# A change to a kernel

A Trainium2 kernel in raw Bass. Each change is traced through the code before it is run; then its result is given, and at the end why.

## The inputs

The reference program's inputs, by name, type and shape:

~~~text
x: float32 [4, 96, 56, 56]
L0_conv_w_qkv: float32 [144, 96]
L0_conv_w_proj: float32 [96, 48]
L0_conv_b_proj: float32 [96]
L1_conv_w_in: float32 [384, 96]
L1_conv_conv_w: float32 [192, 1, 3, 3]
L1_conv_conv_b: float32 [192]
L1_conv_x_proj_weight: float32 [8, 38, 192]
L1_conv_dt_projs_weight: float32 [8, 192, 6]
L1_conv_dt_projs_bias: float32 [8, 192]
L1_conv_A_logs: float32 [1536, 16]
L1_conv_Ds: float32 [1536]
L1_conv_ln_w: float32 [192]
L1_conv_ln_b: float32 [192]
L1_conv_w_out: float32 [96, 192]
L2_conv_w1: float32 [192, 96]
L2_conv_b1: float32 [192]
L2_conv_w2: float32 [96, 192]
L2_conv_b2: float32 [96]
L2_conv_ln_w: float32 [96]
L2_conv_ln_b: float32 [96]
L3_conv_in_proj_w: float32 [384, 96]
L3_conv_conv_w: float32 [192, 1, 3, 3]
L3_conv_conv_b: float32 [192]
L3_conv_x_proj_w: float32 [4, 38, 192]
L3_conv_dt_proj_w: float32 [4, 192, 6]
L3_conv_dt_proj_b: float32 [4, 192]
L3_conv_A_log: float32 [4, 192, 16]
L3_conv_Ds: float32 [4, 192]
L3_conv_ln_g: float32 [192]
L3_conv_ln_b: float32 [192]
L3_conv_c1_w: float32 [384, 192, 1, 1]
L3_conv_c1_b: float32 [384]
L3_conv_bn1_g: float32 [384]
L3_conv_bn1_b: float32 [384]
L3_conv_bn1_m: float32 [384]
L3_conv_bn1_v: float32 [384]
L3_conv_c2_w: float32 [384, 1, 3, 3]
L3_conv_c2_b: float32 [384]
L3_conv_bn2_g: float32 [384]
L3_conv_bn2_b: float32 [384]
L3_conv_bn2_m: float32 [384]
L3_conv_bn2_v: float32 [384]
L3_conv_c3_w: float32 [96, 384, 1, 1]
L3_conv_c3_b: float32 [96]
L3_conv_se1_w: float32 [48, 96]
L3_conv_se1_b: float32 [48]
L3_conv_se2_w: float32 [96, 48]
L3_conv_se2_b: float32 [96]
~~~

## The kernel

This version passes the check below. Parts that the changes do not touch are left out, as marked.

~~~python
from contextlib import ExitStack
import numpy as np
import concourse.bass as bass
from concourse import mybir
F32 = mybir.dt.float32
BF16 = mybir.dt.bfloat16
ALU = mybir.AluOpType
ACT = mybir.ActivationFunctionType
AX = mybir.AxisListType
H = W = 56
L = H * W
T = 448
NT = L // T
C = 96
NI = 4
# ... lines 16 to 18 left out
        self.PS = ctx.enter_context(nc.psum_tensor("PS", [128, 8, 512], F32))
# ... lines 20 to 91 left out
NG, NS = 3 * NI, 13 * NT
# ... lines 93 to 96 left out
def max_units(at):
    return range(at * 175 // NS, (at + 1) * 175 // NS)
def prep_items(at):
    return [f for f in range(PREP) if 3 * f // 2 + 1 == at]
def finish_item(at):
    if 35 <= at < 35 + 2 * NT:
        return ("scale" if (at - 35) % 2 == 0 else "add"), (at - 35) // 2
    return {9: ("out", 0), 22: ("recip", 0)}.get(at, (None, 0))
def bank7_uses():
# ... lines 106 to 120 left out
    for g in range(NG):
        b, h = divmod(g, 3)
        for at in range(NS):
# ... lines 124 to 126 left out
            m = g * NS + at - 3
            if m >= 0 and m % 13 == 12:
                last = divmod(m // 13, NT)
            what, qc = finish_item(at)
            if g and what == "add":
                use("add", g - 1, qc)
            if h == 1 and b + 1 < NI:
                for f in prep_items(at):
# ... lines 135 to 142 left out
def attention(chip, K, D, src, dst, scr):
    PS = chip.PS
    scale = float(C) ** -0.5
    B7 = bank7_uses()
    with ExitStack() as ctx:
# ... lines 148 to 183 left out
        def pe(e):
# ... lines 185 to 229 left out
            def pv(m):
                g, at = divmod(m, NS)
                qc, pi = divmod(at, 13)
                b, h = divmod(g, 3)
                if at == 0 and h == 0:
# ... lines 235 to 259 left out
            for g in range(NG):
# ... lines 261 to 265 left out
                for at in range(NS):
                    qc, pi = divmod(at, 13)
                    n = g * NS + at
                    units = list(max_units(at)) if g + 1 < NG else []
# ... lines 270 to 288 left out
                    what, fq = finish_item(at)
# ... lines 290 to 293 left out
                    if h == 1 and b + 1 < NI:
                        for f in prep_items(at):
# ... lines 296 to 304 left out
        def act(e):
# ... lines 306 to 356 left out
            for g in range(NG):
                b, h = divmod(g, 3)
                for at in range(NS):
                    pi = at % 13
                    n = g * NS + at
# ... lines 362 to 373 left out
                    if h == 1 and b + 1 < NI:
                        for f in prep_items(at):
# ... lines 376 to 381 left out
        def dve(e):
# ... lines 383 to 464 left out
            for g in range(NG):
                b, h = divmod(g, 3)
                for at in range(NS):
                    units = list(max_units(at)) if g + 1 < NG else []
                    if units:
                        maximum(g + 1, units.pop(0))
                    what, qc = finish_item(at)
# ... lines 472 to 475 left out
                    if h == 1 and b + 1 < NI:
                        for f in prep_items(at):
# ... lines 478 to 486 left out
        def sp(e):
# ... lines 488 to 533 left out
            for g in range(NG):
# ... lines 535 to 541 left out
                for at in range(NS):
                    what, qc = finish_item(at)
# ... lines 544 to 557 left out
def pieces(order, j, w):
# ... lines 559 to 563 left out
    step, n1 = (w + 1, 56 - j8) if order == 2 else (w - 1, j8 + 1)
    wrap = -56 if order == 2 else 56
    out = [(j8, [[1, 8], [step, n1]], 0, [[56, 8], [1, n1]])]
    if n1 < 56:
        out.append((j8 + wrap + n1 * step, [[1, 8], [step, 56 - n1]], n1, [[56, 8], [1, 56 - n1]]))
# ... lines 569 to 576 left out
        self.pre, self.ratio, self.scans, self.width, self.dup = pre, ratio, scans, width, dup
# ... lines 578 to 618 left out
def front(chip, K, D, lay, pair, src, xc, zd):
    PS, pre, w = chip.PS, lay.pre, lay.width
# ... lines 621 to 626 left out
    with ExitStack() as ctx:
# ... lines 628 to 673 left out
        def act(e):
# ... lines 675 to 707 left out
            at, where = 3, finishes(groups)
            for m in range(9 * len(groups["G"])):
                g, j = divmod(m, 9)
                c, t = groups["G"][g]
                while at < rows_in(c, t):
                    drain(at)
                    at += 1
                if j == 0:
                    e.wait_ge(drained, rows_in(c, t))
                split.act(e, c, t, g, j)
                if at < len(tiles):
                    drain(at)
                    at += 1
                for who, k in where.get(m, []):
                    finish(who, k)
            for who, k in where.get("last", []):
                finish(who, k)
        def dve(e):
            def mean(i):
                s, m, v, r = (small[:, i, j:j + 1] for j in range(4))
                e.wait_ge(gn_mm, 2 * i + 1)
                e.tensor_copy(m, PS[0:C, 4 + i, 0:1]).then_inc(gn_mean, 1)
            def inverse(i):
                s, m, v, r = (small[:, i, j:j + 1] for j in range(4))
                e.wait_ge(gn_act, 2 * i + 2)
                e.reciprocal(s, r).then_inc(gn_done, 1)
            def scale(i):
                s, m, v, r = (small[:, i, j:j + 1] for j in range(4))
                e.wait_ge(gn_done, 2 * i + 1)
                e.wait_ge(gn_mean, i + 1)
                e.tensor_scalar(xg[i][:], xg[i][:], m, s, ALU.subtract, ALU.mult).then_inc(gn_done, 1)
            for i in range(2):
                e.wait_ge(x_ld[i], 16)
                e.reduce_sum(small[:, i, 0:1], xg[i][:], axis=AX.X).then_inc(gn_sum, 1)
                if i == 0:
                    mean(0)
            inverse(0)
            mean(1)
            scale(0)
            inverse(1)
            scale(1)
            e.wait_ge(w_ld, 48)
            for g, (c, t) in enumerate(groups["D"]):
                e.wait_ge(drained, rows_in(c, t))
                if g >= 4:
                    e.wait_ge(ready, finished_after(groups, "D", g - 4))
                taps(e, PS[:, 4 + g % 4, 0:T], pad, cw, c, t, tapped, g)
        def pool(e):
            edges(e, pad, pad_zero)
            e.wait_ge(w_ld, 48)
            for k in range(9):
                a = e.tensor_scalar(diag[:, k, :], K["ident"][:], cw[:, 2, k:k + 1], None, ALU.mult)
            a.then_inc(diag_ready, 1)
            for g in range(len(groups["G"])):
                if g >= 2:
                    e.wait_ge(ready, finished_after(groups, "G", g - 2))
                split.pool(e, g, pacc[:, g % 2, :])
            if lay.dup:
                e.wait_ge(ready, len(groups["D"]) + len(groups["G"]))
                e.wait_ge(drained, len(tiles))
                for c in range(3):
                    e.tensor_copy(view(xc, c * H * w + 56, [[w, 56], [1, 8]]), view(xc, c * H * w, [[w, 56], [1, 8]]))
        def sp(e):
            for i in range(2):
                e.dma_start(xg[i][:], src[2 * pair + i]).then_inc(x_ld[i], 16)
            for t, k in ((win, "win"), (cw, "cw"), (cb, "cb")):
                e.dma_start(t[:], D[pre + k]).then_inc(w_ld, 16)
            for n, (kind, t, c) in enumerate(tiles):
                if kind == "z":
                    e.wait_ge(drained, n + 1)
                    e.dma_start(zd[pair, :, c - 3, t * T:t * T + T], zst[:, c - 3, :]).then_inc(z_out[c - 3], 16)
            for c in range(3):
                e.wait_ge(z_out[c], 16 * NT)
        chip.stage(pe, act, dve, pool, sp)
        sems.zero()
def finishes(groups):
    out, last = {}, 9 * len(groups["G"]) - 1
    for who, late in (("D", 6), ("G", 4)):
        for g in range(len(groups[who])):
            m = (last + 1) * (g + 1) // len(groups[who]) + late
            out.setdefault(m if m <= last else "last", []).append((who, g))
    return out
def finished_after(groups, who, g):
    where, n = finishes(groups), 0
    for m in list(range(9 * len(groups["G"]))) + ["last"]:
        for k in where.get(m, []):
            n += 1
# ... lines 795 to 801 stand in the diff
    ON_DVE = 1 if ratio else 2
    NBS = 5 if ratio else 6
    HB, YB, XB = (3, 4, 7) if ratio else (2, 4, 7)
    NA, NW = (6, 3) if ratio else (2, 0)
    TW = T + 1
    NQS = NK * NT
    NG = 16 * NQS
    NU = 3 * NG
    n = H * w
    def X(q, c):
        return PS[:, (XB, HB, 2 if ratio else HB + 1)[c] if q == 0 else XB, 0:T]
    def use(q, what, c=0):
        return 7 * q + {"proj": 0, "delta": 1, "total": 4}[what] + c
    def tile(q):
        k, j = divmod(q, NT)
        order, rev = lay.scans[k]
        return k, j, order, rev, (NT - 1 - j if rev else j)
    with ExitStack() as ctx:
        sb = lambda n, s, d=F32: chip.sb(ctx, n, s, d)
        xp = sb("xp", [128, 2, 3, 76])
        dw = sb("dw", [12, 2, 3, 128])
        A = sb("A", [128, NK, 3, 16])
        db = sb("db", [128, NK, 3])
        ds = sb("ds", [128, 3, NK])
        dsum = sb("dsum", [128, 3])
        xs, dl, du = sb("xs", [128, 3, T]), sb("dl", [128, 2, 3, T]), sb("du", [128, 2, 3, T])
        w1 = sb("w1", [128, 3, T])
        if ratio:
            cs = sb("cs", [128, 2, 3, T])
            one = K["one"][:, 0:1].broadcast_to([128, T])
            A2 = sb("A2", [128, NK, 3, 16])
            Ar = sb("Ar", [128, NA, TW])
        else:
            lg = sb("lg", [128, 3, T])
        dts, rows = sb("dts", [12, T]), sb("rows", [64, T])
        BC = sb("BC", [128, NBS, 2, T])
        Tr = sb("Tr", [128, NTR, 3, T if ratio else TW])
        Hr = sb("Hr", [128, NH, 3 - ON_DVE, TW])
        Hc = sb("Hc", [128, NHC, 3, T])
        st, still = sb("st", [128, 16, 3]), sb("still", [128, 3])
        sems = Sems(chip, ctx)
        c_ld, set_up, a_exp, y_init = sems("c_ld"), sems("set_up"), sems("a_exp"), sems("y_init")
        zeroed, seeded = sems("zeroed"), sems("seeded")
        xp_ld = [sems("xp_ld") for _ in range(2)]
        x_full, x_free, xs_ready = sems("x_full"), sems("x_free"), sems("xs_ready")
        rows_out = sems("rows_out")
        bc_ld = [sems("bc_ld") for _ in range(NBS)]
        expd, onep, minus, logd = (sems(s) for s in ("expd", "onep", "minus", "logd"))
        du_ready, cs_ready = sems("du_ready"), sems("cs_ready")
        total_read = cs_ready if ratio else du_ready
        t_done, a_done, s_done, h_done, hp_done, y_done = (sems(s + "_done") for s in ("t", "a", "s", "h", "hp", "y"))
        w_done, t2_done = sems("w_done"), sems("t2_done")
        st_done, y_free, merged = sems("st_done"), sems("y_free"), sems("merged")
        def decay_at(u, first):
            return Ar[:, u % NA, first:TW] if ratio else PS[:, u % NA, first:TW]
        def input_at(g, c):
            return PS[:, (3 * g + c) % NW, 0:TW] if ratio else Tr[:, g % NTR, c, :]
        def state_at(g, c, first):
            return PS[:, HB + c, first:TW] if c < ON_DVE else Hr[:, g % NH, c - ON_DVE, first:TW]
        def seed_at(g):
            return Ar[:, 3 * g % NA:3 * g % NA + 3, 0] if ratio else Tr[:, g % NTR, :, 0]
        def logs(q):
            return cs[:, q % 2] if ratio else lg
        def pe(e):
            def proj(q):
                k = q // NT
                e.wait_ge(xs_ready, 3 * (q + 1))
                e.wait_ge(xp_ld[k % 2], 32 * (k // 2 + 1))
                if q:
                    e.wait_ge(x_free, use(q, "proj"))
                    e.wait_ge(total_read, 3 * q)
                for c in range(3):
                    a = e.matmul(PS[0:76, XB, 0:T], xp[:, k % 2, c, :], xs[:, c, :], start=(c == 0), stop=(c == 2))
                a.then_inc(x_full, 1)
            def pre_delta(q, c):
                e.wait_ge(x_free, use(q, "delta", c if q else 0))
                e.matmul(X(q, c), dw[:, q // NT % 2, c, :], dts[:], start=True, stop=True).then_inc(x_full, 1)
            def total(q, c):
                s, X_ = q % 2, X(q, c)
                e.wait_ge(x_free, use(q, "total", c) if q else use(q, "delta", c) + 1)
                e.wait_ge(minus, q + 1 if ratio else 3 * q + c + 1)
                if c and q:
                    e.wait_ge(total_read, 3 * q + c)
                e.matmul(X_, K["ident"][:], du[:, s, c, :], start=True, stop=False)
                e.matmul(X_, K["nident" if ratio else "ident"][:], w1[:, c, :], start=False, stop=False)
                e.wait_ge(logd, 3 * q + c + 1)
# ... lines 888 to 902 stand in the diff
                q, nn = divmod(g, 16)
                for c in range(3):
                    if nn == 0:
                        seed(q, c)
                    if c < ON_DVE:
                        e.wait_ge(h_done, ON_DVE * g + c + 1)
                    elif c == ON_DVE:
                        e.wait_ge(hp_done, g + 1)
                    e.matmul(PS[:, YB + c, 0:T], K["ident"][:], Hc[:, g % NHC, c, :], start=False,
                             stop=(nn == 15)).then_inc(y_done, 1)
            def seed(q, c):
                k, j, order, rev, jj = tile(q)
                if q:
                    e.wait_ge(y_free, 3 * (q - 1) + c + 1)
                else:
                    e.wait_ge(y_init, 1)
                for i, p in enumerate(pieces(order, jj, w)):
                    off, dims, ro, rd = mirrored(*p) if rev else p
                    e.matmul(view(PS[:, YB + c, :], ro, rd), K["ident"][:], view(yacc, c * n + off, dims),
                             start=(i == 0), stop=False)
            for r in range(16):
                prepare(0, r)
                prepare_late(0, r)
            for g in range(NG):
                q, r = divmod(g, 16)
                if q + 1 < NQS:
                    prepare(q + 1, r)
                if g:
                    gather_n(g - 1)
                if q + 1 < NQS:
                    prepare_late(q + 1, r)
            gather_n(NG - 1)
        def act(e):
            def gather(q, c):
                k, j, order, rev, jj = tile(q)
                if q:
                    e.wait_ge(x_full, use(q - 1, "proj") + 1)
                    e.wait_ge(du_ready, 3 * q)
                for off, dims, ro, rd in pieces(order, jj, w):
                    ro, rd = run_dims(ro, rd, rev)
                    a = e.activation(view(xs, c * T + ro, rd), view(xc, c * n + off, dims), ACT.Copy)
                a.then_inc(xs_ready, 1)
            def keep_rows(q):
                if q:
                    e.wait_ge(rows_out, 32 * q)
                e.activation(rows[:], PS[0:64, XB, 0:T], ACT.Copy).then_inc(x_free, 1)
            def keep_dts(q):
                if q:
                    e.wait_ge(x_full, use(q - 1, "delta", 2) + 1)
                e.wait_ge(x_full, use(q, "proj") + 1)
                e.activation(dts[:], PS[64:76, XB, 0:T], ACT.Copy)
            def absolute(q, c):
                s, k = q % 2, q // NT
                if q >= 2:
                    e.wait_ge(t_done, 16 * (q - 1))
                e.wait_ge(x_full, use(q, "delta", c) + 1)
                e.activation(du[:, s, c, :], X(q, c), ACT.Abs, bias=db[:, k, c:c + 1])
            def positive(q, c):
                s, k = q % 2, q // NT
                e.activation(dl[:, s, c, :], X(q, c), ACT.Relu, bias=db[:, k, c:c + 1]).then_inc(x_free, 1)
            def expo(q, c):
                d = du[:, q % 2, c, :]
                e.wait_ge(x_free, use(q, "delta", c) + 1)
                e.activation(d, d, ACT.Exp, scale=-1.0).then_inc(expd, 1)
            def one_plus(q, c):
                e.wait_ge(expd, 3 * q + c + 1)
                if q:
                    e.wait_ge(x_full, use(q - 1, "total", c) + 1)
                e.activation(w1[:, c, :], du[:, q % 2, c, :], ACT.Identity, bias=K["one"][:]).then_inc(onep, 1)
            def minus_w(q, c):
                e.wait_ge(onep, 3 * q + c + 1)
                e.activation(w1[:, c, :], w1[:, c, :], ACT.Identity, scale=-1.0, bias=K["one"][:]).then_inc(minus, 1)
            def loga(q, c):
                e.wait_ge(expd, 3 * q + c + 1)
                if ratio and q:
                    e.wait_ge(cs_ready, 3 * q)
                e.activation(logs(q)[:, c, :], du[:, q % 2, c, :], ACT.Ln, bias=K["one"][:]).then_inc(logd, 1)
            def delta(q, c):
# ... lines 981 to 1006 stand in the diff
                for off, dims, ro, rd in pieces(order, jj, w):
                    ro, rd = run_dims(ro, rd, rev)
                    a = e.activation(view(yacc, c * n + off, dims), view(PS[:, YB + c, :], ro, rd), ACT.Copy)
                a.then_inc(y_free, 1)
            def decay(u):
                g, c = divmod(u, 3)
                q, nn = divmod(g, 16)
                e.wait_ge(x_free, use(q, "total", 2) + 1)
                if u >= NA:
                    e.wait_ge(s_done, u - NA + 1)
                e.activation(decay_at(u, 1), dl[:, q % 2, c, :], ACT.Exp, scale=A[:, q // NT, c, nn:nn + 1]).then_inc(a_done, 1)
            def weight(u):
                g, c = divmod(u, 3)
                q, nn = divmod(g, 16)
                e.wait_ge(cs_ready, 3 * (q + 1))
                if u >= NW:
                    e.wait_ge(s_done, u - NW + 1)
                if u == 0:
                    e.wait_ge(zeroed, 1)
                e.activation(PS[:, u % NW, 1:TW], cs[:, q % 2, c, :], ACT.Tanh, scale=A2[:, q // NT, c, nn:nn + 1],
# ... lines 1027 to 1033 stand in the diff
                e.wait_ge(s_done, 3 * g + 3)
                e.activation(st[:, nn, ON_DVE:3], Hr[:, g % NH, :, T], ACT.Copy).then_inc(st_done, 1)
            def seed(g):
                q, nn = divmod(g, 16)
                ring = NA // 3 if ratio else NTR
                if g >= ring:
                    e.wait_ge(s_done, 3 * (g - ring + 1))
                if q % NT:
                    e.wait_ge(st_done, 2 * (g - 15))
                else:
                    e.wait_ge(zeroed, 1)
# ... lines 1045 to 1057 stand in the diff
            made = 0
            seed(0)
            for u in range(-2, NU):
                g, c = divmod(u, 3)
                q, r = divmod(g, 16)
                s = 3 * r + c
                if ratio and u + 2 < NU:
                    weight(u + 2)
                while made < min(u + 3, NU):
                    decay(made)
                    made += 1
                if u < 0:
                    continue
                if c == 0 and g + 1 < NG:
# ... lines 1072 to 1086 stand in the diff
            def inputs(q, c):
                s = q % 2
                e.wait_ge(x_free, use(q, "total", c) + 1)
                e.tensor_tensor(du[:, s, c, :], X(q, c), xs[:, c, :], ALU.mult).then_inc(du_ready, 1)
            def one_less(q):
                e.wait_ge(expd, 3 * (q + 1))
                if q:
                    e.wait_ge(x_full, use(q - 1, "total", 2) + 1)
                e.tensor_scalar(w1[:], du[:, q % 2], 1.0, 1.0, ALU.add, ALU.subtract).then_inc(minus, 1)
            def cumsum(q, c):
                s = q % 2
                e.wait_ge(x_free, use(q, "total", c) + 1)
                if q:
                    e.wait_ge(cs_ready, 3 * q)
                if q >= 2:
                    e.wait_ge(w_done, 48 * (q - 1))
# ... lines 1103 to 1112 stand in the diff
                e.wait_ge(t_done, g + 1)
                p = PS[:, u % NW, 1:TW]
                e.scalar_tensor_tensor(out=p, in0=p, scalar=1.0, in1=Tr[:, g % NTR, c, :], op0=ALU.add,
                                       op1=ALU.mult).then_inc(t2_done, 1)
            def scan(g, c):
                u = 3 * g + c
                q, nn = divmod(g, 16)
                e.wait_ge(a_done, u + 1)
                e.wait_ge(seeded, g + 1)
                if ratio:
                    e.wait_ge(t2_done, u + 1)
                else:
                    e.wait_ge(t_done, g + 1)
                if c < ON_DVE and g:
                    e.wait_ge(h_done, ON_DVE * (g - 1) + c + 1)
                    e.wait_ge(st_done, 2 * g - 1)
                elif c >= ON_DVE and g >= NH:
                    e.wait_ge(hp_done, g - NH + 1)
                    e.wait_ge(st_done, 2 * (g - NH + 1))
                e.tensor_tensor_scan(state_at(g, c, 0), decay_at(u, 0), input_at(g, c), 1.0 if ratio else 0.0,
                                     ALU.mult, ALU.add).then_inc(s_done, 1)
            def project(g, c):
                e.wait_ge(s_done, 3 * g + c + 1)
                if g >= NHC:
                    e.wait_ge(y_done, 3 * (g - NHC) + c + 1)
                e.tensor_tensor(Hc[:, g % NHC, c, :], state_at(g, c, 1), BC[:, g % NBS, 1, :], ALU.mult).then_inc(h_done, 1)
            e.wait_ge(c_ld, 48)
            if ratio:
                e.tensor_scalar(A2[:], A[:], 0.5, None, ALU.mult).then_inc(set_up, 1)
                e.wait_ge(set_up, 1)
                e.tensor_scalar(A[:], A[:], -1.0, None, ALU.mult).then_inc(set_up, 1)
                e.wait_ge(set_up, 2)
                e.tensor_scalar(A2[:], A2[:], -1.0, None, ALU.mult).then_inc(set_up, 1)
            e.reduce_sum(dsum[:], ds[:], axis=AX.X)
            e.memset(still[:], 0.0)
            if not ratio:
                e.memset(PS[:, 0:NA, 0:1], 0.0).then_inc(zeroed, 1)
            for s in range(48):
                prepare(0, s)
            if ratio:
                e.wait_ge(x_free, use(0, "total", 2) + 1)
                e.wait_ge(cs_ready, 3)
                e.memset(PS[:, 0:NW, 0:1], 0.0).then_inc(zeroed, 1)
            e.wait_ge(zeroed, 1)
            if not ratio:
                e.wait_ge(a_exp, 1)
                e.tensor_scalar(A[:], A[:], -1.0, None, ALU.mult).then_inc(set_up, 1)
            if ratio:
                input2(0)
            for g in range(NG):
                q, r = divmod(g, 16)
                if ratio:
                    input2(3 * g + 1)
                scan(g, 0)
                if q + 1 < NQS:
                    prepare(q + 1, 3 * r)
                if ratio:
                    input2(3 * g + 2)
                scan(g, 1)
                if q + 1 < NQS:
                    prepare(q + 1, 3 * r + 1)
                for c in range(ON_DVE):
                    project(g, c)
                if ratio and g + 1 < NG:
                    input2(3 * g + 3)
                scan(g, 2)
                if q + 1 < NQS:
                    prepare(q + 1, 3 * r + 2)
            e.wait_ge(y_free, 3 * NQS)
            if lay.dup:
                left = view(yacc, 0, [[w, 3 * H], [1, 8]])
                e.tensor_tensor(left, left, view(yacc, 56, [[w, 3 * H], [1, 8]]), ALU.add).then_inc(merged, 1)
                e.wait_ge(merged, 1)
            for c in range(3):
                y, x = (view(t, c * n, [[w, H], [1, 56]]) for t in (yacc, xc))
                if ratio:
                    e.tensor_scalar(y, y, dsum[:, c:c + 1], None, ALU.add)
                else:
                    e.scalar_tensor_tensor(out=y, in0=x, scalar=dsum[:, c:c + 1], in1=y, op0=ALU.mult, op1=ALU.add)
        def pool(e):
            def inputs(q, c):
                s = q % 2
                e.wait_ge(x_free, use(q, "total", c) + 1)
                e.tensor_tensor(du[:, s, c, :], dl[:, s, c, :], xs[:, c, :], ALU.mult).then_inc(du_ready, 1)
            def prepare(q, r):
                if ratio and 11 <= r < 14:
                    inputs(q, r - 11)
            def input1(g):
# ... lines 1201 to 1205 left out
                elif g >= NTR:
                    e.wait_ge(s_done, 3 * (g - NTR + 1))
# ... lines 1208 to 1210 left out
            def project(g):
                e.wait_ge(s_done, 3 * g + 3)
                if g >= NHC:
                    e.wait_ge(y_done, 3 * (g - NHC) + 3)
                m = 3 - ON_DVE
                c_ = BC[:, g % NBS, 1:2, :].broadcast_to([128, m, T])
                e.tensor_tensor(Hc[:, g % NHC, ON_DVE:3], Hr[:, g % NH, :, 1:TW], c_, ALU.mult).then_inc(hp_done, 1)
            e.memset(yacc[:], 0.0).then_inc(y_init, 1)
            for r in range(16):
                prepare(0, r)
            input1(0)
            input1(1)
            for g in range(NG):
# ... lines 1224 to 1228 left out
                if q + 1 < NQS:
                    prepare(q + 1, r)
            project(NG - 1)
        def sp(e):
            def load(k):
                s = k % 2
                if k >= 2:
                    e.wait_ge(x_full, use((k - 1) * NT - 1, "delta", 2) + 1)
# ... lines 1237 to 1244 left out
            def spread(g):
# ... lines 1246 to 1248 left out
                if g >= NBS:
                    e.wait_ge(t_done, g - NBS + 1)
                    e.wait_ge(h_done, ON_DVE * (g - NBS + 1))
# ... lines 1252 to 1256 left out
            for t, k in ((db, "db"), (A, "A"), (ds, "ds")):
                e.dma_start(t[:], D[pre + k]).then_inc(c_ld, 16)
# ... lines 1259 to 1273 left out
        self.PS, self.K, self.yacc, self.w = chip.PS, K, yacc, w
# ... lines 1275 to 1378 left out
    PS, w = chip.PS, L1.width
# ... lines 1380 to 1481 left out
class Fold:
    def __init__(self, sb, sems, name, K, bias):
        self.K, self.bias = K, bias
        self.t, self.o = sb(name, [128, 4, 3]), sb(name + "o", [128, 2, 3])
        self.root, self.step = sems("root"), sems("step")
    def act(self, e):
        e.activation(self.o[:, 0], self.t[:, 3], ACT.Sqrt, bias=self.K["eps5"][:]).then_inc(self.root, 1)
    def dve(self, e):
        t, o = self.t, self.o
        e.wait_ge(self.root, 1)
        e.reciprocal(o[:, 1], o[:, 0]).then_inc(self.step, 1)
        e.wait_ge(self.step, 1)
        e.tensor_tensor(o[:, 0], o[:, 1], t[:, 0], ALU.mult).then_inc(self.step, 1)
        e.wait_ge(self.step, 2)
        e.tensor_tensor(o[:, 1], self.bias, t[:, 2], ALU.subtract).then_inc(self.step, 1)
        e.wait_ge(self.step, 3)
        e.tensor_tensor(o[:, 1], o[:, 1], o[:, 0], ALU.mult).then_inc(self.step, 1)
        e.wait_ge(self.step, 4)
        e.tensor_tensor(o[:, 1], o[:, 1], t[:, 1], ALU.add).then_inc(self.step, 1)
# ... lines 1501 to 1506 left out
def tail3(chip, K, D, pair, src, dst, yacc, zd):
    PS, w = chip.PS, L3.width
    NK = 2 * NT
    with ExitStack() as ctx:
# ... lines 1511 to 1607 left out
        def act(e):
            def drain(k, c):
                t = k % NT
                u = place[k, c]
                if u == 0:
                    e.wait_ge(pad_zero, 1)
                    e.wait_ge(folds[0].step, 5)
# ... lines 1615 to 1664 left out
            for r in range(NK + 11):
# ... lines 1666 to 1672 left out
                if r == 6:
                    e.wait_ge(folds[1].step, 5)
# ... lines 1675 to 1677 left out
                for n in range(3):
                    if 0 <= r - 6 < NK:
                        a = relu(r - 6, sorted(range(3), key=lambda c: "PDG".index(TAIL_TAPS[r - 6][c]))[n])
# ... lines 1681 to 1691 left out
        def dve(e):
# ... lines 1693 to 1701 left out
            def total(i):
                e.wait_ge(reduced, NT * (i + 1))
                e.reduce_sum(sm[:], sums[:, i, :], axis=AX.X).then_inc(pooled, 1)
# ... lines 1705 to 1719 left out
            for r in range(NK + 5):
# ... lines 1721 to 1726 left out
                if r == NT + 7:
                    total(0)
# ... lines 1729 to 1737 left out
            total(1)
            final(1)
        def pool(e):
            for r in range(NK + 5):
# ... lines 1742 to 1752 left out
                if 0 <= k < NK and "G" in TAIL_TAPS[k]:
                    c = TAIL_TAPS[k].index("G")
# ... lines 1755 to 1821 left out
def local(chip, K, D, src, dst, scr):
    PS = chip.PS
# ... lines 1824 to 1832 left out
    with ExitStack() as ctx:
# ... lines 1834 to 1844 left out
        S, R, E = sb("S", [112, 2, 616]), sb("R", [112, 2, 616]), sb("E", [112, 2, 616])
# ... lines 1846 to 1878 left out
        def pe(e):
# ... lines 1880 to 1935 left out
            def gather(n):
                b, i, j = tile(n)
                if i == 0 and j == 0:
                    e.wait_ge(fe_ld, 320 * (b + 1))
                e.wait_ge(w_kept, n + 1)
                if n:
                    e.wait_ge(added, n)
                first, rest = key_blocks(i, j)
                blocks = [(k, q, kn) for k, (q, _, kn) in enumerate(first)] + \
                         [(4 + k, q, kn) for k, (q, _, kn) in enumerate(rest)]
                for u, (k, q, kn) in enumerate(blocks):
                    a = e.matmul(PS[0:C, 4, 0:112], FE[0:kn, b % 2, j, q, :], WT[0:kn, n % 2, k, :],
                                 start=(u == 0), stop=(u == len(blocks) - 1))
                a.then_inc(gathered, 1)
# ... lines 1950 to 1967 left out
            for r in range(STEPS + 13):
                b, s = divmod(r, NTL)
                items = small_products(s) if b + 1 < NI else (None,) * 3
                if r < STEPS:
                    similar(r)
                if items[0]:
                    before(b + 1, items[0])
                if 0 <= r - 2 < STEPS:
                    turn(r - 2)
                if items[1]:
                    before(b + 1, items[1])
                if 0 <= r - 3 < STEPS:
                    gather(r - 3)
                if items[2]:
                    before(b + 1, items[2])
# ... lines 1983 to 1989 left out
        def act(e):
# ... lines 1991 to 2061 left out
            for r in range(STEPS + 12):
                b, s = divmod(r, NTL)
                items = small_products(s) if b + 1 < NI else (None,) * 3
                if items[0]:
                    before(b + 1, items[0])
                if 0 <= r - 2 < STEPS:
                    keep(r - 2)
                if items[1]:
                    before(b + 1, items[1])
                if r < STEPS:
                    exponent(r)
                if items[2]:
                    before(b + 1, items[2])
# ... lines 2075 to 2080 left out
        def dve(e):
            def total(b):
                e.wait_ge(xg_ld, 16 * (b + 1))
                e.reduce_sum(s_, xg[:], axis=AX.X).then_inc(gn_dve, 1)
# ... lines 2085 to 2167 left out
            total(0)
# ... lines 2169 to 2171 left out
            for r in range(STEPS + 14):
# ... lines 2173 to 2194 left out
                if more and s == 0:
                    total(b + 1)
# ... lines 2197 to 2417 left out
def make(nc, v, stages=(0, 1, 2, 3)):
    arrays = {"x": np.ascontiguousarray(np.asarray(v["x"]))}
    arrays.update(layout(v))
    D = {n: nc.dram_tensor(f"in_{n}", a.shape, F32, kind="ExternalInput").ap() for n, a in arrays.items()}
    out = nc.dram_tensor("out_0", (NI, C, H, W), F32, kind="ExternalOutput").ap()
    program(nc, D, D.pop("x"), out, stages)
    return {f"in_{n}": a for n, a in arrays.items()}
def kernel(**inputs):
# ... lines 2426 to 2428 left out
    arrays = make(nc, inputs)
    r = _run(nc, [arrays], core_ids=[0])
    return r.results[0]["out_0"]
~~~

## The check

Each version is built for the chip and then run in the instruction-level simulator with its race detector on. The run must end, and the outputs must be finite and agree with the reference within bounds. A version can fail by a data race, a semaphore race, a deadlock, NaN or inf, wrong values, a read of memory that it has not written, or a refusal by the build. The simulator fills memory that was never written with NaN and refuses most reads of bytes that still belong to an earlier tile.

## Change 1, to the kernel above

~~~diff
--- before.py
+++ after.py
@@ -795,7 +795,6 @@
             if k == (who, g):
                 return n
 NHC, NTR, NH = 3, 3, 3
-FIRST = [3, 4, 5, 7, 8] + [s for c in range(3) for s in (10 + 3 * c, 11 + 3 * c, 12 + 3 * c, 19 + c, 22 + c, 25 + c)] + [31, 35, 40]
 def scans(chip, K, D, lay, pair, xc, yacc, bcd):
     PS, pre, w = chip.PS, lay.pre, lay.width
     NK, ratio = len(lay.scans), lay.ratio
@@ -888,15 +887,21 @@
                 e.matmul(X_, K["ident"][:], logs(q)[:, c, :], start=False, stop=False)
                 e.matmul(X_, K["ident"][:], dl[:, s, c, :], start=False, stop=True).then_inc(x_full, 1)
             def prepare(q, r):
-                if r == 2:
+                if r == 3:
                     proj(q)
-                elif 3 <= r < 6:
-                    pre_delta(q, r - 3)
-                elif r == 11:
+                elif r in (4, 5):
+                    pre_delta(q, r - 4)
+                elif r == 6 and not ratio:
+                    pre_delta(q, 2)
+                elif r == (10 if ratio else 9):
+                    total(q, 0)
+                elif r == 11 and ratio:
                     total(q, 1)
             def prepare_late(q, r):
-                if r == 9:
-                    total(q, 0)
+                if r == 6 and ratio:
+                    pre_delta(q, 2)
+                elif r == 10 and not ratio:
+                    total(q, 1)
                 elif r == 12:
                     total(q, 2)
             def gather_n(g):
@@ -981,26 +986,22 @@
                 e.wait_ge(x_full, use(q, "total", c) + 1)
                 e.activation(dl[:, q % 2, c, :], X(q, c), ACT.Copy).then_inc(x_free, 1)
             def prepare(q, s):
-                if 3 <= s < 6:
-                    gather(q, s - 3)
-                elif s == 7:
-                    keep_dts(q)
-                elif s == 8:
-                    keep_rows(q)
-                elif s in (10, 13, 16):
-                    absolute(q, s // 3 - 3)
-                elif s in (11, 14, 17):
-                    positive(q, s // 3 - 3)
-                elif s in (12, 15, 18):
-                    expo(q, s // 3 - 4)
-                elif not ratio and 19 <= s < 22:
-                    one_plus(q, s - 19)
-                elif not ratio and 22 <= s < 25:
-                    minus_w(q, s - 22)
-                elif not ratio and 25 <= s < 28:
-                    loga(q, s - 25)
-                elif s in (31, 35, 40):
-                    delta(q, (31, 35, 40).index(s))
+                for step, at in SIDE.items():
+                    if s in at:
+                        step(q, at.index(s))
+            def logs_together(q, i):
+                for c in range(3):
+                    loga(q, c)
+            def rows_or_dts(q, i):
+                (keep_dts, keep_rows)[i](q)
+            if ratio:
+                SIDE = {gather: (5, 7, 8), rows_or_dts: (10, 11), absolute: (13, 17, 21), positive: (14, 18, 22),
+                        expo: (16, 20, 23), logs_together: (25,), delta: (32, 36, 41)}
+            else:
+                SIDE = {gather: (4, 6, 7), rows_or_dts: (10, 11), absolute: (13, 16, 19), positive: (14, 17, 20),
+                        expo: (15, 18, 21), one_plus: (22, 23, 25), minus_w: (24, 27, 30), loga: (26, 28, 31),
+                        delta: (29, 35, 41)}
+            MERGE = (1, 2, 4) if ratio else (0, 1, 3)
             def merge(q, c):
                 k, j, order, rev, jj = tile(q)
                 e.wait_ge(y_done, 48 * q + 45 + c + 1)
@@ -1027,7 +1028,7 @@
                              bias=K["lneps"][:]).then_inc(w_done, 1)
             def keep_psum(g):
                 nn = g % 16
-                e.wait_ge(h_done, ON_DVE * (g + 1))
+                e.wait_ge(s_done, 3 * g + ON_DVE)
                 e.activation(st[:, nn, 0:ON_DVE], PS[:, HB:HB + ON_DVE, T], ACT.Copy).then_inc(st_done, 1)
             def keep_sbuf(g):
                 nn = g % 16
@@ -1045,13 +1046,23 @@
                 e.activation(seed_at(g), st[:, nn, :] if q % NT else still[:], ACT.Copy).then_inc(seeded, 1)
             if not ratio:
                 e.preload_act_table_set("natural_log_exp_and_others")
-            for s in range(48) if ratio else FIRST:
-                if s == 10:
-                    e.wait_ge(c_ld, 48)
-                prepare(0, s)
-                if ratio and s == 24:
-                    for c in range(3):
-                        loga(0, c)
+            for c in range(3):
+                gather(0, c)
+            keep_dts(0)
+            keep_rows(0)
+            e.wait_ge(c_ld, 48)
+            for c in range(3):
+                absolute(0, c)
+                positive(0, c)
+                expo(0, c)
+                if not ratio:
+                    one_plus(0, c)
+                    minus_w(0, c)
+                    loga(0, c)
+            if ratio:
+                logs_together(0, 0)
+            for c in range(3):
+                delta(0, c)
             if not ratio:
                 e.activation(A[:], A[:], ACT.Exp).then_inc(a_exp, 1)
             e.wait_ge(set_up, 3 if ratio else 1)
@@ -1072,15 +1083,12 @@
                     seed(g + 1)
                 if c == 2:
                     keep_sbuf(g)
-                if q and s < 3:
-                    merge(q - 1, s)
+                if c == 1:
+                    keep_psum(g)
+                if q and s in MERGE:
+                    merge(q - 1, MERGE.index(s))
                 if q + 1 < NQS:
                     prepare(q + 1, s)
-                    if ratio and s == 24:
-                        for i in range(3):
-                            loga(q + 1, i)
-                if c == 1:
-                    keep_psum(g)
             for c in range(3):
                 merge(NQS - 1, c)
         def dve(e):
@@ -1103,10 +1111,11 @@
                 e.tensor_tensor_scan(cs[:, s, c, :], one, X(q, c), 0.0 if q % NT == 0 else cs[:, 1 - s, c, T - 1:T],
                                      ALU.mult, ALU.add).then_inc(cs_ready, 1)
             def prepare(q, s):
-                if ratio and s == 22:
+                if ratio and s == 26:
                     one_less(q)
-                elif s in (32, 36, 41):
-                    (cumsum if ratio else inputs)(q, (32, 36, 41).index(s))
+                elif s in AFTER:
+                    (cumsum if ratio else inputs)(q, AFTER.index(s))
+            AFTER = (33, 37, 42) if ratio else (31, 37, 42)
             def input2(u):
                 g, c = divmod(u, 3)
                 e.wait_ge(w_done, u + 1)
~~~

### Trace

1. Hunks in order.
 - `FIRST` goes.
 - PE `prepare`/`prepare_late`: `proj`, `pre_delta` and `total` change slots (X bank 7; banks 7/3/2 or 7/2/3 at q=0; `x_full`, `x_free`).
 - ACT `prepare` becomes the `SIDE` table; `MERGE` is new (banks 4-6, `y_free`).
 - `keep_psum` waits `s_done >= 3*g + ON_DVE` instead of `h_done >= ON_DVE*(g+1)` (bank 3 for ratio, banks 2 and 3 otherwise).
 - The ACT prologue is written out.
 - In the ACT loop `keep_psum` moves ahead of `merge` and `prepare`.
 - DVE `one_less` goes from s=22 to 26; `cumsum`/`inputs` use `AFTER`.

2. `FIRST` had one printed user, the old ACT prologue, which is replaced. `SIDE` is assigned after `prepare` is defined but before it is called, and the same holds for `AFTER`. No slot number repeats within a table, so `at.index(s)` gives c = 0, 1, 2. This closes.

3. Order on `x_full`. `use` gives proj 7q, delta 7q+1..3, total 7q+4..6. Ratio PE issues r=3 proj, r=4 and 5 delta 0 and 1, r=6 late delta 2, r=10 total 0, r=11 total 1, r=12 late total 2. The other mode issues 3, 4, 5, 6, 9, late 10, late 12. Both keep the old count order. `x_free` on ACT runs keep_rows (11), positive (14, 18, 22 or 14, 17, 20), delta (32, 36, 41 or 29, 35, 41), again in count order.

4. Can the new slots deadlock in the ratio mode? PE at r=3 needs the third `gather` at s=8 (r=2). ACT there needs scan(r2,2), whose projects need `y_done` of three steps earlier, already issued. PE r=4 needs `keep_rows` at s=11 (r=3). Late r=6 needs `positive(1)` at s=18 (r=6,c=0), and PE has by then gathered r=5. `total(0)` at r=10 needs `one_less` at s=26 and `logs_together` at s=25. `delta(0)` is at 32, `cumsum(0)` at 33; `total(1)` at r=11 needs that cumsum, whose scan(r11,0) needs gathers only through r=7 or so. `delta(1)` is at 36, `cumsum(1)` at 37, late `total(2)` at r=12; then 41 and 42. Each wait points at an earlier slot or one reachable without the waiter, so no cycle appears.

5. The other mode. `total(0)` at r=9 needs minus at 24 and log at 26 (r=8). `inputs(0)` at s=31 follows `delta(0)` at 29. Late `total(1)` at r=10 needs `total_read` from s=31 (r=10,c=1), minus at 27 and log at 28. Late `total(2)` needs s=37, minus at 30 and log at 31. The last pair is 41 and 42, before the next chunk's input. The pool loop body is partly left out, but its printed `inputs` wait on `x_free`, which now comes at s=41 instead of 40, within the same r=13.

6. Could interleaving `one_plus`, `minus_w` and `loga` overwrite `w1` or `lg` under PE? `one_plus(q,c)` waits `x_full >= use(q-1,"total",c)+1`; `loga(q,c)` comes later on the same queue (22 then 26, 23 then 28, 25 then 31), so `lg[c]` is covered. `du` is overwritten by `inputs` only after `x_free` for total c, posted by `delta`, which waited for the matmul that read it. Closed.

7. Prologue. ACT gathers, keeps dts and rows, waits `c_ld` 48 before the first use of `db`, then runs absolute through expo per c. PE `pre_delta(0,c)` needs only `keep_rows`. Ratio `delta(0,0)` needs `one_less(0)`, which needs `expd` 3, already posted by the three `expo`. All operands have writers. It ends.

8. `MERGE`. For ratio, c=2 moves to s=4 (r=1,c=1). PE `seed(q,2)` runs in `gather_n(16q)` at r=1 and waits `y_free`. ACT reaches s=4 needing only scan(r1,0), and DVE projects there need `y_done` of the previous chunk, already issued. The seeding order and the bank 4-6 hand-off remain guarded by `y_done` and `y_free`.

9. `keep_psum`, data side. `scan(g,c)` for c < ON_DVE writes `PS[:, HB + c, 0:TW]`. Column T is ready at `s_done` 3g+1 (ratio) or 3g+2 (other). For g=0 that is 1 or 2, for g=5 it is 16 or 17. The next overwrite, `scan(g+1,0)`, waits `st_done >= 2*(g+1)-1 = 2g+1`, exactly `keep_psum(g)` since `keep_sbuf(g)` follows it. So the bytes read are right and are not overwritten early.

10. `keep_psum`, bank side. Which other engine touches bank HB after that scan? DVE `project(g, c)` does: `e.tensor_tensor(Hc[...], state_at(g, c, 1), ...)`, and `state_at` for c < ON_DVE is `PS[:, HB + c, 1:TW]`. The old wait on `h_done`, posted by `project`, put the ACT read after those DVE reads. The new wait lets ACT start once the scan is done, and `project` waits only on `s_done` too. Nothing printed orders the two: `project` does not wait on `st_done`, and ACT does not wait on `h_done`.

11. Trip g=0, ON_DVE=2. DVE finishes scan(0,1), `s_done` = 2, then runs project(0,0) on bank 2 and project(0,1) on bank 3. ACT, released by the same value, reads column T=448 of banks 2 and 3 on all 128 partitions. ACT may be delayed by other work, but no wait forces it past both projects. For ratio, project(g,0) on bank 3 comes after scan(g,1), and ACT may reach it late or early: same exposure. Column T lies inside 1:TW, so even the bytes are shared.

12. Both are reads, so values alone raise no race. The Trainium skill's PSUM page, however, counts ScalarE and VectorE reads of one bank and quadrant as `PSUM_COLLISION`, reads against reads included, with wrong data for colliding readers. `keep_sbuf`, whose source is SBUF, always waited only on `s_done`; the asymmetry fits a bank guard that has now gone.

13. Weighing: the slot moves close and no deadlock is met. The one unordered pair is ACT `keep_psum` against DVE `project` on bank HB, repeated every step. The forecast is a PSUM bank conflict reported as a race. The doubt is whether the detector counts two reads.

Verdict before the run: it fails with a data race (chance of passing: 35 in 100).

### Result

The version failed with a data race.

~~~text
PsumBankConflict: PSUM bank conflict (core 0): Activation READ(PS) and the earlier DVE READ(PS) both use PSUM bank 2, partitions 0-31, and nothing orders them: the earlier instruction is DVE instruction #2559 and engine Activation is only synchronized with DVE instructions through #2558.
Prior Instruction I-48623 : DVE TensorTensor wait:S[s_done_158]>=1 out=[dt.float32@Hc_129_set:[[4032, 128], [1, 448]]] in=[dt.float32@PS_set+1025:[[4096, 128], [1, 448]], dt.float32@BC_126_set+448:[[5376, 128], [1, 448]]] op=AluOpType.mult  update:S[h_done_159]++1
Current Instruction I-30549 : ACT Activation wait:S[s_done_158]>=2 out=[dt.float32@st_130_set:[[48, 128], [1, 2]]] in=[dt.float32@PS_set+1472:[[4096, 128], [512, 2]], 0, 1, 0] func=ActivationFunctionType.Copy  update:S[st_done_164]++1
~~~

## Trying a fix

Steps 10 and 11 found this: the DVE TensorTensor #2559 at PS+1025 is `project(0, 0)` on bank 2, and the Activation read at PS+1472 is `keep_psum(0)`, released by `s_done` >= 2. That orders it only through #2558. Restoring its `h_done` wait orders it after every project.

~~~diff
--- before.py
+++ after.py
@@ -1029,5 +1029,5 @@
             def keep_psum(g):
                 nn = g % 16
-                e.wait_ge(s_done, 3 * g + ON_DVE)
+                e.wait_ge(h_done, ON_DVE * (g + 1))
                 e.activation(st[:, nn, 0:ON_DVE], PS[:, HB:HB + ON_DVE, T], ACT.Copy).then_inc(st_done, 1)
             def keep_sbuf(g):
~~~

`h_done` reaches `ON_DVE * (g + 1)` after all projects that read the HB banks, and `st_done` still holds back the next scan. The new risk is a deadlock, since `keep_psum` now precedes `merge` and `prepare`. The projects need `gather_n(g - 3)`, and the DVE slots at 31 and 37 need `delta` at 29, 35 or 36, all earlier on ACT. A fault hidden among the other moved slots is the remaining doubt. Chance of passing: 88 in 100.

The patched version passed the check.

The run confirms that the restored wait cures the fault, with the rest of change 1 kept; the patched version was not run on a chip. It gives up the overlap of ACT's read with `project`, the early release that change 1 added. "after every project" is too wide: the wait covers DVE's projects through step g, while Pool's `project` posts `hp_done`. The moved slots passed together, so none is proven alone.

## Why change 1 failed

The Trainium skill's PSUM page gives the rule: two engines must not access one bank and quadrant at once, reads against reads included. It measured ScalarE and VectorE reads raising the error in 20 of 20 executes, with wrong data. By that measurement, such reads that overlap on a chip can do the same. Before the change, `e.wait_ge(h_done, ON_DVE * (g + 1))` protected these lines, since DVE's `project` increments `h_done`.

The trace in hindsight. Steps 10 to 12 decided it, and the pair is the one in step 11. The result settles step 13's doubt: the detector counts two reads.

Step 5 is false where, under "The other mode", it speaks of the pool's "printed `inputs`": Pool calls them only under `if ratio and 11 <= r < 14`, so that mode's `inputs` are DVE's, at 31, 37 and 42. The verdict does not rest on it. Step 5 also leaned on a partly left-out Pool loop.

Step 10's "`project` waits only on `s_done` too" is not exact: from g = 3 (`NHC`) on, DVE's `project` also waits on `y_done`, which PE posts for step g - 3, so that wait does not order it against `keep_psum(g)`.

The trace named no second fault. The patched version keeps the PE, `SIDE` and `MERGE` slots of steps 3 to 6 and 8, the prologue of step 7 and the new place of `keep_psum`. Its pass bears out all of these together.

To carry over. When a wait on a PSUM reader is moved from a consumer's semaphore to the producer's, check which other engine still reads that bank and quadrant, since two reads need an order as well.
